# A change to a kernel

A Trainium2 kernel in raw Bass. Each change is traced through the code before it is run; then its result is given, and at the end why.

## The inputs

The reference program's inputs, by name, type and shape:

~~~text
L0_attn_x: float32 [8, 512, 128]
L0_attn_Wqkv: float32 [384, 128]
L0_attn_Wo: float32 [128, 128]
L0_attn_log_xi: float32 [16]
L0_attn_pi_gate_logit: float32 [16]
L0_attn_e_gate_logit: float32 [16]
L0_ffn_wqkv: float32 [2, 128, 1536]
L0_ffn_q_scale: float32 [2, 64]
L0_ffn_k_scale: float32 [2, 64]
L0_ffn_wo: float32 [2, 512, 128]
L0_ffn_ln_g: float32 [2, 128]
L0_ffn_ln_b: float32 [2, 128]
L0_ffn_w1: float32 [2, 128, 682]
L0_ffn_b1: float32 [2, 682]
L0_ffn_w2: float32 [2, 341, 128]
L0_ffn_b2: float32 [2, 128]
~~~

## The kernel

This version passes the check below. Parts that the changes do not touch are left out, as marked.

~~~python
from contextlib import ExitStack
import concourse.bass as bass
from concourse import mybir
F32 = mybir.dt.float32
BF16 = mybir.dt.bfloat16
I32 = mybir.dt.int32
ALU = mybir.AluOpType
ACT = mybir.ActivationFunctionType
AX = mybir.AxisListType
P = 128
SEQS, TOK, DM = 8, 512, 128
NT = TOK // P
AH, AD = 16, 8
PAIRS = AH // 2
LAYERS, FH, FD = 2, 8, 64
CH = FH // 2
WIN = 64
HID = int(DM * 4 * 2 / 3)
HCH = [(j * P, min(P, HID - j * P)) for j in range((HID + P - 1) // P)]
LNS = 2 + LAYERS
Q_PARTS, K_PARTS = (0, 0, 1, 1, 0, 2), (0, 1, 0, 1, 2, 0)
DECAY_ROW = len(Q_PARTS) * AD
MAX_ROW = DECAY_ROW + 6
K_SCORE, K_SHIFTED = MAX_ROW, MAX_ROW + 3
RSQRT_MAGIC = 0x5F3759DF
NEWTON = 3
RSQRT_STEPS = 2 + 3 * NEWTON
SECTION = {0: (0, 512), 1: (512, 384), 3: (896, 128), 2: (1024, 256)}
PT_COLS = 1280
PASS = [((0,), 0, 512), ((1, 3), 512, 512), ((2,), 1024, 256)]
GROUP = 4
GROUPS = AH // GROUP
ST_UNITS = len(PASS) * GROUP
A_SPREAD = 7
A_PROJ = 9
A_S = 22
S_UNITS = AH * NT
A_MAXT = A_S + S_UNITS // 2 + 1
A_ST = A_MAXT + 5
A_TAIL = A_ST + GROUPS * ST_UNITS
A_TICKS = A_TAIL + 17
F_RSQRT, F_QKT, F_ATT = 11, 13, 18
F_WO = F_ATT + 13
F_LN = F_WO + 2
F_MLP = F_LN + 7
F_LAYER = F_MLP + 7
F_TICKS = LAYERS * F_LAYER + 3
def merged():
    a = [0.3] * A_TICKS
    for k in range(S_UNITS // 2):
        a[A_S + k] = 0.7
    for k in range(GROUPS * ST_UNITS):
        a[A_ST + k] = 0.8
    f = [0.5] * F_TICKS
    for l in range(LAYERS):
        for k in range(1, 13):
            f[F_LAYER * l + k] = 1.5
        for k in range(13):
            f[F_LAYER * l + F_ATT + k] = 3.5
        for k in (F_WO, F_MLP, F_MLP + 1, F_MLP + 5):
            f[F_LAYER * l + k] = 3.0
    at = []
    for who, cost in (("A", a), ("F", f)):
        done, total = 0.0, sum(cost)
        for k, c in enumerate(cost):
            at.append((done / total, who, k))
            done += c
    return [(who, k) for _, who, k in sorted(at)]
def build(nc, x, consts, a_w, a_vec, f_w, f_vec, out):
    (ident_d, causal_d, band_d, posfreq_d, pos_d, sign_d, rope_d) = consts
    (awqk_d, awv_d, awo_d) = a_w
    (pi_gate_d, log_xi_d, e_gate_d) = a_vec
    (wqkv_d, wo_d, w1_d, w2_d) = f_w
    (qkscale_d, ln_gb_d, b1_d, b2_d) = f_vec
    with ExitStack() as ctx:
        def sb(name, shape, dt=F32):
            return ctx.enter_context(nc.sbuf_tensor(name, shape, dt))
        ident = sb("ident", [P, P])
        ident_b = sb("ident_b", [P, P], BF16)
        causal = sb("causal", [P, 2, P], BF16)
        band = sb("band", [P, 2, P], BF16)
        mean_w = sb("mean_w", [P, P])
        awqk = sb("awqk", [P, 4, P])
        awv = sb("awv", [P, P])
# ... lines 85 to 87 left out
        w1 = sb("w1", [P, LAYERS, 2 * HID])
        w2 = sb("w2", [P, LAYERS, len(HCH), P])
        ln_gb = sb("ln_gb", [P, LAYERS, 2])
        b1 = sb("b1", [P, LAYERS, 2, len(HCH)])
        b2 = sb("b2", [P, LAYERS])
        a_rot = sb("a_rot", [P, 4, TOK])
# ... lines 94 to 96 left out
        sign = sb("sign", [P, 1])
        dec = sb("dec", [AH, 8])
        x_in = sb("x_in", [P, NT, DM])
        xT = sb("xT", [P, TOK])
# ... lines 101 to 105 left out
        part = sb("part", [P, 2, 3, TOK], BF16)
        qP = sb("qP", [P, PAIRS, TOK], BF16)
        kP = sb("kP", [P, PAIRS, TOK], BF16)
        negm = sb("negm", [P, NT, 2, PAIRS])
        negm_r = sb("negm_r", [P, NT, 2, PAIRS])
# ... lines 111 to 138 left out
        qT = sb("qT", [P, CH, TOK])
        kT = sb("kT", [P, CH, WIN + TOK])
        v_own = sb("v_own", [P, NT, FH, FD + 1])
        v_cross = sb("v_cross", [P, NT, FH, FD + 1])
        nm = sb("nm", [P, 2, CH])
        rlf = sb("rlf", [P, 2, CH])
# ... lines 145 to 147 left out
        ps = ctx.enter_context(nc.psum_tensor("ps", [P, 8, 512], F32))
        F_BANKS = 5
        def fbank(n):
            return ps[:, 3 + n % F_BANKS, :]
        per_round = {}
        def sem(name, per):
            s = ctx.enter_context(nc.semaphore(name))
            per_round[id(s)] = per
            return s
        def after(s, rnd, n):
            return rnd * per_round[id(s)] + n
# ... lines 159 to 164 left out
        xT_ps = sem("xT_ps", 1)
        xT_sb = sem("xT_sb", 1)
        a_ln_mean = sem("a_ln_mean", 2)
        a_ln_cent = sem("a_ln_cent", 2)
        a_ln_sq = sem("a_ln_sq", 2)
        a_ln_var = sem("a_ln_var", 2)
        a_ln_rsqrt = sem("a_ln_rsqrt", 2 * RSQRT_STEPS)
        a_ln_spread = sem("a_ln_spread", 2)
        a_ln_out = sem("a_ln_out", 2)
        a_proj = sem("a_proj", 5)
        a_prod = sem("a_prod", 4)
        a_rot_sum = sem("a_rot_sum", 2)
        a_hi = sem("a_hi", 2)
        a_rest = sem("a_rest", 2)
        a_mid = sem("a_mid", 2)
        a_lo = sem("a_lo", 2)
        a_packed = sem("a_packed", 16 * 4 * len(Q_PARTS))
        a_v = sem("a_v", 1)
        a_s = sem("a_s", S_UNITS)
        a_max = sem("a_max", S_UNITS)
        a_maxparts = sem("a_maxparts", 4)
        a_maxT = sem("a_maxT", 1)
        a_maxT_sb = sem("a_maxT_sb", 1)
        a_max_in = sem("a_max_in", 32)
        a_st = sem("a_st", GROUPS * ST_UNITS)
        a_exp = sem("a_exp", GROUPS * ST_UNITS)
        a_pv = sem("a_pv", GROUPS)
        a_o_sb = sem("a_o_sb", GROUPS)
        a_oT = sem("a_oT", GROUPS)
        a_rl = sem("a_rl", GROUPS)
        a_norm = sem("a_norm", GROUPS)
        a_oN_T = sem("a_oN_T", 1)
        a_oA = sem("a_oA", 1)
        a_y = sem("a_y", 1)
        a_x1 = sem("a_x1", 1)
        res_kept = sem("res_kept", 1)
        f_shift = sem("f_shift", 4)
        f_proj = sem("f_proj", 3 * NT)
# ... lines 203 to 212 left out
        f_v = sem("f_v", NT)
        f_v_cross = sem("f_v_cross", 32)
        f_s = sem("f_s", 2 * NT)
        f_max = sem("f_max", 2 * NT)
# ... lines 217 to 269 left out
        def ring_bank(what):
            return ps[:, ring_at[what] % 2, :]
        MERGED = merged()
        ALONE_A = [("A", k) for k in range(A_TICKS)]
        ALONE_F = [("F", k) for k in range(F_TICKS)]
        N_CONST = 16 * (16 + 6 * LAYERS)
        block = ctx.enter_context(nc.Block())
        @block.sync
        def _(sp):
# ... lines 279 to 296 left out
            for side, (dst, row0) in enumerate(((qP, DECAY_ROW), (kP, DECAY_ROW + 3))):
                for par in range(2):
                    for p3 in range(3):
                        row = 64 * par + row0 + p3
                        sp.dma_start(dst[row:row + 1, :, :],
                                     part[PAIRS * par:PAIRS * par + PAIRS, side, p3, :]).then_inc(decay_in, 16)
            sp.wait_ge(decay_in, 16 * 12)
            def pack(i):
                for side, (dst, order) in enumerate(((qP, Q_PARTS), (kP, K_PARTS))):
                    sp.wait_ge(a_lo, after(a_lo, i, side + 1))
                    sp.wait_ge(a_mid, after(a_mid, i, side + 1))
                    sp.wait_ge(a_hi, after(a_hi, i, side + 1))
                    for par in range(2):
                        for seg, p3 in enumerate(order):
                            row = 64 * par + AD * seg
                            sp.dma_start(dst[row:row + AD, :, :],
                                         part[64 * par:64 * par + 64, side, p3, :]).then_inc(a_packed, 16)
            def pack_max(i):
                sp.wait_ge(a_maxT_sb, after(a_maxT_sb, i, 1))
                for par in range(2):
                    row = 64 * par + MAX_ROW
                    sp.dma_start(qP[row:row + 3, :, :], mT[3 * PAIRS * par:3 * PAIRS * (par + 1), :]).then_inc(a_max_in, 16)
            with sp.Fori(0, SEQS - 1) as i:
                pack(i)
# ... lines 321 to 356 left out
        def _(act):
# ... lines 358 to 367 left out
            def attention(k, i):
                if k == 1:
                    act.wait_ge(xT_ps, after(xT_ps, i, 1))
                    act.copy(xT[:], ps[:, 0, :]).then_inc(xT_sb, 1)
                if k == 4:
                    act.wait_ge(a_ln_cent, after(a_ln_cent, i, 1))
# ... lines 374 to 377 left out
                if k == A_PROJ + 3:
                    act.wait_ge(a_proj, after(a_proj, i, 5))
                    act.copy(vA[:, :, :, 0:AD], ps[:, 2, :].rearrange("p (t h d) -> p t h d", t=NT, h=AH)).then_inc(a_v, 1)
                if k == A_PROJ + 4:
                    act.wait_ge(a_rest, after(a_rest, i, 1))
# ... lines 383 to 388 left out
                if k == A_MAXT + 1:
                    act.wait_ge(a_maxT, after(a_maxT, i, 1))
                    act.copy(mT[:], ps[0:6 * PAIRS, 0, :]).then_inc(a_maxT_sb, 1)
                m = k - A_ST
                if 1 <= m <= GROUPS * ST_UNITS:
# ... lines 394 to 401 left out
                if n == 2 and 1 <= g <= GROUPS:
                    act.wait_ge(a_pv, after(a_pv, i, g))
                    if g >= 2:
                        act.wait_ge(a_oT, after(a_oT, i, g - 1))
                    act.copy(oP[:], ps[:, 2, :]).then_inc(a_o_sb, 1)
                if k == A_TAIL + 7:
                    act.wait_ge(a_oN_T, after(a_oN_T, i, 1))
                    act.copy(oA[:], ps[:, 2, :]).then_inc(a_oA, 1)
                if k == A_TAIL + 12:
                    act.wait_ge(a_ln_cent, after(a_ln_cent, i, 2))
                    act.activation(sq[:], xf[:], ACT.Square).then_inc(a_ln_sq, 1)
            def layers(k, i):
                l, k = divmod(k, F_LAYER)
                lay = i * LAYERS + l
                if l == LAYERS:
# ... lines 417 to 424 left out
                    u = k - 2
                    act.wait_ge(f_proj, after(f_proj, lay, u + 1))
                    if u >= 2:
                        act.wait_ge(f_ss, after(f_ss, lay, u - 1))
                    act.activation(sqf[:, u % 2, :], fbank(u), ACT.Square).then_inc(f_sq, 1)
                if 2 + 2 * NT <= k < 2 + 3 * NT:
                    u = k - 2
                    t = u - 2 * NT
                    act.wait_ge(f_proj, after(f_proj, lay, u + 1))
                    act.copy(v_own[:, t, :, 0:FD], fbank(u).rearrange("p (h d) -> p h d", h=FH)).then_inc(f_v, 1)
                if F_QKT < k <= F_QKT + NT:
                    for u in (2 * (k - F_QKT) - 2, 2 * (k - F_QKT) - 1):
                        act.wait_ge(f_qkT, after(f_qkT, lay, u + 1))
                        t = u % NT
                        dst = qT[:, :, P * t:P * t + P] if u < NT else kT[:, :, WIN + P * t:WIN + P * t + P]
                        act.copy(dst, fbank(3 * NT + u).rearrange("p (c q) -> p c q", c=CH)).then_inc(f_qkT_sb, 1)
                if k == F_QKT + 2:
                    act.wait_ge(f_v, after(f_v, lay, NT))
                    act.dma_start(v_cross[0:WIN, :, :, :], v_own[0:WIN, :, :, :]).then_inc(f_v_cross, 16)
                    act.dma_start(v_cross[WIN:P, 1:NT, :, :], v_own[WIN:P, 0:NT - 1, :, :]).then_inc(f_v_cross, 16)
                v = k - F_ATT
                if 1 <= v <= 2 * NT:
                    w = v - 1
                    act.wait_ge(f_shifted, after(f_shifted, lay, w + 1))
                    act.activation(ex[:, w % 2], ex[:, w % 2], ACT.Exp).then_inc(f_exp, 1)
                if 2 <= v < 2 + 2 * NT:
                    w = v - 2
                    act.wait_ge(f_pT, after(f_pT, lay, w + 1))
                    if w >= 2:
                        act.wait_ge(f_o, after(f_o, lay, w - 1))
                    act.copy(pTf[:, w % 2], fbank(2).rearrange("p (c q) -> p c q", c=CH)).then_inc(f_pT_sb, 1)
                if 6 <= v < 6 + 2 * NT and v % 2 == 0:
                    t = (v - 6) // 2
                    act.wait_ge(f_oT, after(f_oT, lay, t + 1))
                    act.copy(oT[:, :, P * t:P * t + P], fbank(4).rearrange("p (c q) -> p c q", c=CH)).then_inc(f_oT_sb, 1)
                if k == F_LN + 2:
                    act.wait_ge(f_ln_cent, after(f_ln_cent, lay, 1))
                    act.activation(sqf[:, 0, :], nT[:], ACT.Square).then_inc(f_ln_sq, 1)
                if k == F_MLP + 2:
                    for j, (_, w) in enumerate(HCH):
                        act.wait_ge(f_w1, after(f_w1, lay, j + 1))
                        act.activation(gel[0:w, j, :], fbank(3 + j)[0:w], ACT.Gelu, bias=b1[0:w, l, 1, j:j + 1]).then_inc(f_gelu, 1)
            for who, k in ALONE_A:
                attention(k, 0)
            with act.Fori(0, SEQS - 1) as i:
                for who, k in MERGED:
                    if who == "A":
                        attention(k, i + 1)
                    else:
                        layers(k, i)
            for who, k in ALONE_F:
                layers(k, SEQS - 1)
            act.wait_ge(y_out, 16 * (SEQS + 1))
        @block.vector
        def _(dve):
            pd = pre_dve
            cnt = [0]
            def link(ins):
                cnt[0] += 1
                ins.then_inc(pd, 1)
                dve.wait_ge(pd, cnt[0])
# ... lines 486 to 503 left out
            TWO_PI = 6.283185307179586
# ... lines 505 to 540 left out
            def a_products(i, units):
                for u in units:
                    dve.wait_ge(a_proj, after(a_proj, i, u + 1))
                    dve.tensor_tensor(prod[:, u, :], ps[:, (u + 1) % 3, :], a_rot[:, u, :], ALU.mult).then_inc(a_prod, 1)
            def a_rotated(i, side):
                dve.wait_ge(a_prod, after(a_prod, i, 2 * side + 2))
                dve.tensor_tensor(rot[:, side, :], prod[:, 2 * side, :], prod[:, 2 * side + 1, :], ALU.add).then_inc(a_rot_sum, 1)
            def a_remainder(i, side):
                dve.wait_ge(a_hi, after(a_hi, i, side + 1))
                dve.tensor_tensor(rot[:, side, :], rot[:, side, :], part[:, side, 0, :], ALU.subtract).then_inc(a_rest, 1)
            def a_lowest(i, side):
                dve.wait_ge(a_mid, after(a_mid, i, side + 1))
                dve.tensor_tensor(part[:, side, 2, :], rot[:, side, :], part[:, side, 1, :], ALU.subtract).then_inc(a_lo, 1)
            def attention(k, i, first):
                for n, (t0, src, dst) in enumerate(((0, xT, xn), (A_TAIL + 8, x1T, xf))):
                    if k == t0 + 3:
                        dve.wait_ge(a_ln_mean, after(a_ln_mean, i, n + 1))
                        if n and not first:
                            dve.wait_ge(f_mid, after(f_mid, (i - 1) * LAYERS, 1))
                        dve.tensor_tensor(dst[:], src[:], ps[:, 1, :], ALU.subtract).then_inc(a_ln_cent, 1)
                    if k == t0 + 6:
                        dve.wait_ge(a_ln_var, after(a_ln_var, i, n + 1))
                        dve.tensor_scalar(rstd[:, 0, :], ps[:, 1, 0:NT], 1e-5, None, ALU.add).then_inc(a_ln_rsqrt, 1)
                        rsqrt(dve, rstd[:, 1, :], rstd[:, 0, :], rstd[:, 2, :], a_ln_rsqrt, i, n * RSQRT_STEPS)
                    if k == t0 + 8:
                        dve.wait_ge(a_ln_spread, after(a_ln_spread, i, n + 1))
                        dve.wait_ge(a_ln_sq, after(a_ln_sq, i, n + 1))
                        dve.tensor_tensor(dst[:], dst[:], ps[:, 0, :], ALU.mult).then_inc(a_ln_out, 1)
                if k == A_PROJ + 1:
                    a_products(i, (0, 1))
                    a_rotated(i, 0)
                    a_products(i, (2,))
                if k == A_PROJ + 3:
                    a_remainder(i, 0)
                    a_products(i, (3,))
                    a_rotated(i, 1)
                if k == A_PROJ + 5:
                    a_lowest(i, 0)
                    a_remainder(i, 1)
                if k == A_PROJ + 7:
                    a_lowest(i, 1)
                if A_S <= k < A_S + S_UNITS // 2:
                    for u in (2 * (k - A_S), 2 * (k - A_S) + 1):
                        h, t = divmod(u, NT)
                        dve.wait_ge(a_s, after(a_s, i, u + 1))
                        dve.tensor_reduce(negm[:, t, h % 2, h // 2:h // 2 + 1], ps[:, u % 3, 0:P * (t + 1)], AX.X,
                                          ALU.max, negate=True).then_inc(a_max, 1)
                if k == A_MAXT - 1:
                    dve.wait_ge(a_max, after(a_max, i, S_UNITS))
                    dve.tensor_copy(negm_p[:, :, :, 0, :], negm[:]).then_inc(a_maxparts, 1)
                    dve.wait_ge(a_maxparts, after(a_maxparts, i, 1))
                    dve.tensor_tensor(negm_r[:], negm[:], negm_p[:, :, :, 0, :], ALU.subtract).then_inc(a_maxparts, 1)
                    dve.wait_ge(a_maxparts, after(a_maxparts, i, 2))
                    dve.tensor_copy(negm_p[:, :, :, 1, :], negm_r[:]).then_inc(a_maxparts, 1)
                    dve.wait_ge(a_maxparts, after(a_maxparts, i, 3))
                    dve.tensor_tensor(negm_p[:, :, :, 2, :], negm_r[:], negm_p[:, :, :, 1, :], ALU.subtract).then_inc(a_maxparts, 1)
                g, n = divmod(k - A_ST, ST_UNITS)
                if n == 5 and 1 <= g <= GROUPS:
                    g -= 1
                    dve.wait_ge(a_oT, after(a_oT, i, g + 1))
                    acc = ring_bank(("oT", g)).rearrange("p (t h d) -> p t h d", t=NT, h=GROUP)
                    dve.reciprocal(rl[:, g % 2], acc[:, :, :, AD]).then_inc(a_rl, 1)
                    dve.wait_ge(a_rl, after(a_rl, i, g + 1))
                    dve.tensor_tensor(oN[:, :, GROUP * g:GROUP * (g + 1), :], acc[:, :, :, 0:AD],
                                      rl[:, g % 2].unsqueeze(3).broadcast_to([P, NT, GROUP, AD]), ALU.mult).then_inc(a_norm, 1)
                if k == A_TAIL + 9:
                    dve.wait_ge(a_y, after(a_y, i, 1))
                    if not first:
                        dve.wait_ge(res_kept, after(res_kept, i - 1, 1))
                    dve.tensor_tensor(x1T[:], xT[:], ps[:, 0, :], ALU.add).then_inc(a_x1, 1)
            def shift(src):
                dve.tensor_copy(hT[0:64, :], src[0:64, :]).then_inc(f_shift, 1)
                dve.tensor_copy(hT[64:P, 1:TOK], src[64:P, 0:TOK - 1]).then_inc(f_shift, 1)
            def layers(k, i):
                l, k = divmod(k, F_LAYER)
                lay = i * LAYERS + l
                if l == LAYERS:
# ... lines 618 to 621 left out
                    return
                src = xf if l == 0 else cur
                if k == 0:
                    if l == 0:
                        dve.wait_ge(a_ln_out, after(a_ln_out, i, 2))
                    else:
                        dve.wait_ge(f_next, after(f_next, lay - 1, 1))
                    shift(src)
# ... lines 630 to 633 left out
                if 3 <= k < 3 + 2 * NT:
# ... lines 635 to 637 left out
                    dve.tensor_reduce(ss[:, 0, u, :], sqf[:, u % 2, :].rearrange("p (h d) -> p h d", h=FH),
                                      AX.X, ALU.add).then_inc(f_ss, 1)
                    if u >= 2:
                        dve.wait_ge(f_rope, after(f_rope, lay, u - 1))
# ... lines 642 to 650 left out
                if k == F_RSQRT:
                    dve.wait_ge(f_ss, after(f_ss, lay, 2 * NT))
                    flat = [ss[:, n].rearrange("p u h -> p (u h)") for n in range(3)]
                    dve.tensor_scalar(flat[0], flat[0], 1e-24, None, ALU.max).then_inc(f_rsqrt, 1)
                    rsqrt(dve, flat[1], flat[0], flat[2], f_rsqrt, lay, 0)
                if F_RSQRT < k <= F_RSQRT + NT:
# ... lines 657 to 676 left out
                if 0 <= v < 2 * NT:
                    dve.wait_ge(f_s, after(f_s, lay, v + 1))
                    sc = fbank(v % 2).rearrange("p (c k) -> p c k", c=CH)
                    dve.tensor_reduce(nm[:, v % 2], sc, AX.X, ALU.max, negate=True).then_inc(f_max, 1)
                    dve.wait_ge(f_max, after(f_max, lay, v + 1))
                    if v >= 2:
# ... lines 683 to 702 left out
                for j, (_, w) in enumerate(HCH):
                    if k == F_MLP + (3, 3, 4)[j]:
                        dve.wait_ge(f_w1, after(f_w1, lay, len(HCH) + j + 1))
                        dve.wait_ge(f_gelu, after(f_gelu, lay, j + 1))
                        dve.scalar_tensor_tensor(hid[0:w, j, :], fbank(3 + len(HCH) + j)[0:w], b1[0:w, l, 0, j:j + 1],
# ... lines 708 to 722 left out
        def _(pe):
            def transpose4(bank, src):
                for t in range(4):
                    last = pe.transpose(bank[:, P * t:P * t + P], src(t), ident[:])
                return last
            def variance(bank, squares):
                for t in range(NT):
                    last = pe.matmul(bank[:, t:t + 1], squares[:, P * t:P * t + P], mean_w[:, 0:1], start=True, stop=True)
                return last
            def spread(bank, y):
                for t in range(NT):
                    last = pe.matmul(bank[:, P * t:P * t + P], y[:, 1, t:t + 1].broadcast_to([P, P]), ident[:],
                                     start=True, stop=True)
                return last
# ... lines 737 to 739 left out
            def a_ring_free(i, what):
                n = ring_at[what]
                if n >= 2:
                    kind, m = ring[n - 2]
                    if kind == "st":
                        pe.wait_ge(a_exp, after(a_exp, i, m + 1))
                    else:
                        pe.wait_ge(a_norm, after(a_norm, i, m + 1))
            def a_values(i, g, j):
                col, w = SECTION[j]
                unit = [n for n, (tiles, _, _) in enumerate(PASS) if j in tiles][0]
                pe.wait_ge(a_exp, after(a_exp, i, ST_UNITS * g + GROUP * (unit + 1)))
                if j == 0 and g:
                    pe.wait_ge(a_o_sb, after(a_o_sb, i, g))
                for hh in range(GROUP):
                    last = pe.matmul(ps[32 * hh:32 * hh + 32, 2, P * j:TOK], vA[:, j, GROUP * g + hh, :],
                                     pT[:, hh, col:col + w], start=(j == 0), stop=(j == 2))
                if j == 2:
                    last.then_inc(a_pv, 1)
            def attention(k, i, first):
                if k == 0:
                    pe.wait_ge(x_loaded, after(x_loaded, i, 16))
                    if not first:
                        pe.wait_ge(a_ln_out, after(a_ln_out, i - 1, 2))
                    transpose4(ps[:, 0, :], lambda t: x_in[:, t, :]).then_inc(xT_ps, 1)
                for n, (t0, src) in enumerate(((0, xT), (A_TAIL + 8, x1T))):
                    if k == t0 + 2:
                        if n:
                            pe.wait_ge(a_x1, after(a_x1, i, 1))
                        else:
                            pe.wait_ge(xT_sb, after(xT_sb, i, 1))
                        pe.matmul(ps[:, 1, :], mean_w[:], src[:], start=True, stop=True).then_inc(a_ln_mean, 1)
                    if k == t0 + 5:
                        pe.wait_ge(a_ln_sq, after(a_ln_sq, i, n + 1))
                        variance(ps[:, 1, :], sq).then_inc(a_ln_var, 1)
                    if k == t0 + A_SPREAD:
                        pe.wait_ge(a_ln_rsqrt, after(a_ln_rsqrt, i, (n + 1) * RSQRT_STEPS))
                        spread(ps[:, 0, :], rstd).then_inc(a_ln_spread, 1)
                if k == A_PROJ:
                    pe.wait_ge(a_ln_out, after(a_ln_out, i, 1))
                    for u in range(3):
                        pe.matmul(ps[:, (u + 1) % 3, :], awqk[:, u, :], xn[:], start=True, stop=True).then_inc(a_proj, 1)
                if k == A_PROJ + 2:
                    pe.wait_ge(a_prod, after(a_prod, i, 2))
                    pe.matmul(ps[:, 1, :], awqk[:, 3, :], xn[:], start=True, stop=True).then_inc(a_proj, 1)
                    for t in range(NT):
                        last = pe.matmul(ps[:, 2, P * t:P * t + P], xn[:, P * t:P * t + P], awv[:], start=True, stop=True)
                    last.then_inc(a_proj, 1)
                if A_S <= k < A_S + S_UNITS // 2:
                    if k == A_S:
                        pe.wait_ge(a_packed, after(a_packed, i, 16 * 4 * len(Q_PARTS)))
                        pe.wait_ge(a_v, after(a_v, i, 1))
                    for u in (2 * (k - A_S), 2 * (k - A_S) + 1):
                        h, t = divmod(u, NT)
                        if u >= 3:
                            pe.wait_ge(a_max, after(a_max, i, u - 2))
                        rows = slice(64 * (h % 2), 64 * (h % 2) + K_SCORE)
                        pe.matmul(ps[:, u % 3, 0:P * (t + 1)], qP[rows, h // 2, P * t:P * t + P],
                                  kP[rows, h // 2, 0:P * (t + 1)], start=True, stop=False)
                        pe.matmul(ps[:, u % 3, P * t:P * t + P], ident_b[:], causal[:, 0, :],
                                  start=False, stop=True).then_inc(a_s, 1)
                if k == A_MAXT:
                    pe.wait_ge(a_maxparts, after(a_maxparts, i, 4))
                    for t in range(NT):
                        last = pe.matmul(ps[0:6 * PAIRS, 0, P * t:P * t + P], negm_p[:, t].rearrange("p a m h -> p (a m h)"),
                                         ident_b[:], start=True, stop=True)
                    last.then_inc(a_maxT, 1)
                m = k - A_ST
                g, n = divmod(m, ST_UNITS)
                if 0 <= m < GROUPS * ST_UNITS:
                    if m == 0:
                        pe.wait_ge(a_max_in, after(a_max_in, i, 32))
                    a_ring_free(i, ("st", m))
                    h = GROUP * g + n % GROUP
                    rows = slice(64 * (h % 2), 64 * (h % 2) + K_SHIFTED)
                    off = 0
                    for c, j in enumerate(PASS[n // GROUP][0]):
                        w = SECTION[j][1]
                        bank = ring_bank(("st", m))
                        pe.matmul(bank[:, off:off + w], kP[rows, h // 2, P * j:P * j + P], qP[rows, h // 2, P * j:TOK],
                                  start=(c == 0), stop=False, skip_group_check=True)
                        last = pe.matmul(bank[:, off:off + P], ident_b[:], causal[:, 1, :], start=False, stop=True,
                                         skip_group_check=True)
                        off += w
                    last.then_inc(a_st, 1)
                if n == 1 and 1 <= g <= GROUPS:
                    a_values(i, g - 1, 2)
# ... lines 827 to 832 left out
                if k == A_TAIL + 6:
                    pe.wait_ge(a_norm, after(a_norm, i, GROUPS))
                    transpose4(ps[:, 2, :], lambda t: oN[:, t].rearrange("p h d -> p (h d)")).then_inc(a_oN_T, 1)
                if k == A_TAIL + 8:
                    pe.wait_ge(a_oA, after(a_oA, i, 1))
                    pe.matmul(ps[:, 0, :], awo[:], oA[:], start=True, stop=True).then_inc(a_y, 1)
            def layers(k, i):
                l, k = divmod(k, F_LAYER)
                lay = i * LAYERS + l
                if l == LAYERS:
# ... lines 843 to 846 left out
                if 1 <= k < 1 + 3 * NT:
# ... lines 848 to 855 left out
                    pe.matmul(fbank(u), hT[:, P * t:P * t + P], wqkv[:, l, CH * P * kind:CH * P * (kind + 1)],
                              start=True, stop=True).then_inc(f_proj, 1)
                if F_QKT <= k < F_QKT + NT:
                    for u in (2 * (k - F_QKT), 2 * (k - F_QKT) + 1):
# ... lines 860 to 877 left out
                if 3 <= v < 3 + 2 * NT:
                    w = v - 3
                    t, par = divmod(w, 2)
                    pe.wait_ge(f_pT_sb, after(f_pT_sb, lay, w + 1))
                    if w == 0:
                        pe.wait_ge(f_v_cross, after(f_v_cross, lay, 32))
                    else:
                        pe.wait_ge(f_norm, after(f_norm, lay, w))
                    for c in range(CH):
                        h = 2 * c + par
                        cols = slice((FD + 1) * c, (FD + 1) * (c + 1))
                        pe.matmul(fbank(3)[0:64, cols], pTf[:, w % 2, c, 0:64], v_cross[:, t, h, :],
                                  start=True, stop=True, skip_group_check=True)
                        last = pe.matmul(fbank(3)[64:P, cols], pTf[:, w % 2, c, 64:P], v_own[:, t, h, :],
                                         start=True, stop=True, skip_group_check=True)
                    last.then_inc(f_o, 1)
                if 5 <= v < 5 + 2 * NT and v % 2:
                    t = (v - 5) // 2
                    pe.wait_ge(f_norm, after(f_norm, lay, 2 * t + 2))
                    if t:
                        pe.wait_ge(f_oT_sb, after(f_oT_sb, lay, t))
                    transpose4(fbank(4), lambda c: oS[:, t % 2, 2 * c:2 * c + 2, :].rearrange("p h d -> p (h d)")).then_inc(f_oT, 1)
                if 0 <= v < 2 * NT:
                    t, par = divmod(v, 2)
                    if v == 0:
                        pe.wait_ge(f_qkT_sb, after(f_qkT_sb, lay, 2 * NT))
                    if v >= 2:
                        pe.wait_ge(f_shifted, after(f_shifted, lay, v - 1))
                    bank = fbank(v % 2)
                    rows = slice(64 * par, 64 * par + 64)
                    pe.matmul(bank.rearrange("p (c k) -> p c k", c=CH), ident_b[:],
                              band[:, 0 if t else 1, :].unsqueeze(1).broadcast_to([P, CH, P]),
                              start=True, stop=False, skip_group_check=True)
                    for c in range(CH):
                        q0 = P * t
                        even, odd = bank[0:64, P * c:P * c + P], bank[64:P, P * c:P * c + P]
                        pe.matmul(even[:, 0:64], qT[rows, c, q0:q0 + 64], kT[rows, c, q0 + 64:q0 + 128],
                                  start=False, stop=True, skip_group_check=True)
                        pe.matmul(even[:, 64:128], qT[rows, c, q0:q0 + 64], kT[rows, c, q0:q0 + 64],
                                  start=False, stop=True, skip_group_check=True)
                        last = pe.matmul(odd, qT[rows, c, q0 + 64:q0 + 128], kT[rows, c, q0 + 64:q0 + 192],
                                         start=False, stop=True, skip_group_check=True)
                    last.then_inc(f_s, 1)
                if k == F_WO:
                    pe.wait_ge(f_oT_sb, after(f_oT_sb, lay, NT))
                    for c in range(CH):
                        last = pe.matmul(fbank(0), wo[:, l, c, :], oT[:, c, :], start=(c == 0), stop=(c == CH - 1))
                    last.then_inc(f_wo, 1)
                if k == F_LN:
                    pe.wait_ge(f_shift, after(f_shift, lay, 4))
                    pe.matmul(fbank(1), mean_w[:], hT[:], start=True, stop=True).then_inc(f_ln_mean, 1)
                if k == F_LN + 3:
                    pe.wait_ge(f_ln_sq, after(f_ln_sq, lay, 1))
                    variance(fbank(1), sqf[:, 0, :]).then_inc(f_ln_var, 1)
                if k == F_LN + 5:
                    pe.wait_ge(f_ln_rsqrt, after(f_ln_rsqrt, lay, RSQRT_STEPS))
                    spread(fbank(2), rstd_f).then_inc(f_ln_spread, 1)
                for n, j, when in ((0, 0, 0), (0, 1, 0), (0, 2, 0), (1, 0, 1), (1, 1, 1), (1, 2, 3)):
                    if k == F_MLP + when:
# ... lines 937 to 940 left out
                        if (n, j) == (1, 2):
                            pe.wait_ge(f_gelu, after(f_gelu, lay, 1))
                        pe.matmul(fbank(3 + len(HCH) * n + j)[0:w], w1[:, l, j0:j0 + w], nT[:],
                                  start=True, stop=True).then_inc(f_w1, 1)
                if k == F_MLP + 5:
                    pe.wait_ge(f_hid, after(f_hid, lay, len(HCH)))
                    for j, (_, w) in enumerate(HCH):
                        last = pe.matmul(fbank(4), w2[0:w, l, j, :], hid[0:w, j, :], start=(j == 0), stop=(j == len(HCH) - 1))
                    last.then_inc(f_w2, 1)
            for who, k in ALONE_A:
                attention(k, 0, True)
            with pe.Fori(0, SEQS - 1) as i:
                for who, k in MERGED:
                    if who == "A":
                        attention(k, i + 1, False)
                    else:
                        layers(k, i)
            for who, k in ALONE_F:
                layers(k, SEQS - 1)
def kernel(L0_attn_x, L0_attn_Wqkv, L0_attn_Wo, L0_attn_log_xi, L0_attn_pi_gate_logit,
           L0_attn_e_gate_logit, L0_ffn_wqkv, L0_ffn_q_scale, L0_ffn_k_scale, L0_ffn_wo,
           L0_ffn_ln_g, L0_ffn_ln_b, L0_ffn_w1, L0_ffn_b1, L0_ffn_w2, L0_ffn_b2):
    import math
    import numpy as np
    import concourse.bacc as bacc
    from concourse.bass_utils import run_bass_kernel_spmd
    f32 = np.float32
    rows = np.arange(P)
    par, dim, pair = rows // 64, (rows % 64) // PAIRS, rows % PAIRS
    head = 2 * pair + par
    order = np.array([2 * p + a for a in range(2) for p in range(PAIRS)])
    neg = f32(-1e30)
    q_, k_ = np.arange(P)[:, None], np.arange(P)[None, :]
    causal = np.stack([np.where(k_ <= q_, f32(0), neg), np.where(k_ >= q_, f32(0), neg)], 1).astype(f32)
    a, b = np.arange(WIN)[:, None], np.arange(WIN)[None, :]
    own, before = np.where(b <= a, f32(0), neg), np.where(b >= a, f32(0), neg)
    none = np.full((WIN, WIN), neg)
    band = np.stack([np.block([[own, before], [before, own]]), np.block([[own, none], [before, own]])], 1).astype(f32)
    kfrac = np.arange(0, AD, 2, dtype=f32) / f32(AD)
    inv = (f32(math.pi) ** (f32(1.0) - kfrac)).astype(f32)
    pos = np.arange(TOK, dtype=f32)
    posfreq = (pos[None, :] * inv[dim // 2][:, None]).astype(f32)
    sign = np.where(dim % 2 == 0, f32(-1), f32(1)).astype(f32)[:, None]
    half = np.arange(0, FD, 2, dtype=f32)
    inv_freq = (f32(1.0) / (f32(10000.0) ** (half / f32(FD)))).astype(f32)
    freqs = (pos[:, None] * inv_freq[None, :]).astype(f32)
    freqs = np.concatenate([freqs, freqs], -1).astype(np.float64)
    base = (half + f32(0.4 * FD)) / f32(1.4 * FD)
    power = (pos - f32(TOK // 2)) / f32(WIN // 2)
    scale = (base[None, :] ** power[:, None]).astype(f32)
    scale = np.concatenate([scale, scale], -1).astype(np.float64)
    rsign = np.where(np.arange(FD) < FD // 2, -1.0, 1.0)
    cos, sin = np.cos(freqs), np.sin(freqs) * rsign
    rope = np.stack([8.0 * cos * scale, 8.0 * sin * scale, cos / scale, sin / scale]).astype(f32)
    rope = rope.reshape(4, NT, P, FD).transpose(2, 0, 1, 3)
    W = np.asarray(L0_attn_Wqkv)
    at = head * AD + dim
    swapped = head * AD + (dim ^ 1)
    awqk = np.stack([W[at].T, W[swapped].T, W[DM + at].T, W[DM + swapped].T], 1)
    b1 = np.zeros((LAYERS, P, 2, len(HCH)), f32)
    for j, (j0, w) in enumerate(HCH):
        for s in range(2):
            b1[:, :w, s, j] = np.asarray(L0_ffn_b1)[:, HID * s + j0:HID * s + j0 + w]
    qk = np.stack([np.asarray(L0_ffn_q_scale), np.asarray(L0_ffn_k_scale)], 1)
    arrays = {
        "x": np.asarray(L0_attn_x),
        "ident": np.eye(P, dtype=f32), "causal": causal, "band": band, "posfreq": posfreq,
        "pos": np.broadcast_to(pos, (AH, TOK)), "sign": sign, "rope": rope,
        "awqk": awqk, "awv": W[2 * DM:].T, "awo": np.asarray(L0_attn_Wo).T,
        "pi_gate": np.asarray(L0_attn_pi_gate_logit)[head][:, None],
# ... lines 1011 to 1013 left out
        "w2": np.asarray(L0_ffn_w2), "qkscale": np.broadcast_to(qk[None], (P,) + qk.shape),
        "ln_gb": np.stack([np.asarray(L0_ffn_ln_g).T, np.asarray(L0_ffn_ln_b).T], 2), "b1": b1,
        "b2": np.asarray(L0_ffn_b2).T,
    }
    arrays = {f"in_{k}": np.ascontiguousarray(v) for k, v in arrays.items()}
    nc = bacc.Bacc("TRN2", target_bir_lowering=False, num_devices=1)
    d = {k[3:]: nc.dram_tensor(k, v.shape, mybir.dt.from_np(v.dtype), kind="ExternalInput").ap()
         for k, v in arrays.items()}
    out = nc.dram_tensor("out", (SEQS, TOK, DM), F32, kind="ExternalOutput").ap()
# ... lines 1023 to 1030 left out
~~~

## The check

Each version is built for the chip and then run in the instruction-level simulator with its race detector on. The run must end, and the outputs must be finite and agree with the reference within bounds. A version can fail by a data race, a semaphore race, a deadlock, NaN or inf, wrong values, a read of memory that it has not written, or a refusal by the build. The simulator fills memory that was never written with NaN and refuses most reads of bytes that still belong to an earlier tile.

## Change 1, to the kernel above

~~~diff
--- before.py
+++ after.py
@@ -33,9 +33,13 @@
 ST_UNITS = len(PASS) * GROUP
 A_SPREAD = 7
 A_PROJ = 9
-A_S = 22
-S_UNITS = AH * NT
-A_MAXT = A_S + S_UNITS // 2 + 1
+A_S = A_PROJ + 13
+S_SLOTS = [slot for h in range(0, AH, 2)
+           for slot in (((h, 3, 0),), ((h, 2, 0), (h, 0, 384)), ((h + 1, 3, 0),),
+                        ((h + 1, 2, 0), (h + 1, 0, 384)), ((h, 1, 0), (h + 1, 1, 256)))]
+SLOTS_PAIR = len(S_SLOTS) // PAIRS
+S_MAXIMA = [7 * (n // SLOTS_PAIR) + (1, 3, 4, 6, 7)[n % SLOTS_PAIR] for n in range(len(S_SLOTS))]
+A_MAXT = A_S + len(S_SLOTS) + 1
 A_ST = A_MAXT + 5
 A_TAIL = A_ST + GROUPS * ST_UNITS
 A_TICKS = A_TAIL + 17
@@ -45,25 +49,32 @@
 F_MLP = F_LN + 7
 F_LAYER = F_MLP + 7
 F_TICKS = LAYERS * F_LAYER + 3
+W_A, W_PACK, W_S, W_MAXT, W_ST = 0.9, 2.5, 0.8, 1.0, 0.8
+W_F, W_PROJ, W_ATT, W_MLP = 1.0, 1.5, 3.5, 2.0
+A_UNTIL = 0.97
 def merged():
-    a = [0.3] * A_TICKS
-    for k in range(S_UNITS // 2):
-        a[A_S + k] = 0.7
+    a = [W_A] * A_TICKS
+    for k in range(A_PROJ + 7, A_S + 1):
+        a[k] = W_PACK
+    for k in range(len(S_SLOTS)):
+        a[A_S + 1 + k] = W_S
+    for k in range(A_MAXT, A_ST + 1):
+        a[k] = W_MAXT
     for k in range(GROUPS * ST_UNITS):
-        a[A_ST + k] = 0.8
-    f = [0.5] * F_TICKS
+        a[A_ST + 1 + k] = W_ST
+    f = [W_F] * F_TICKS
     for l in range(LAYERS):
         for k in range(1, 13):
-            f[F_LAYER * l + k] = 1.5
+            f[F_LAYER * l + k] = W_PROJ
         for k in range(13):
-            f[F_LAYER * l + F_ATT + k] = 3.5
+            f[F_LAYER * l + F_ATT + k] = W_ATT
         for k in (F_WO, F_MLP, F_MLP + 1, F_MLP + 5):
-            f[F_LAYER * l + k] = 3.0
+            f[F_LAYER * l + k] = W_MLP
     at = []
-    for who, cost in (("A", a), ("F", f)):
+    for who, cost, until in (("A", a, A_UNTIL), ("F", f, 1.0)):
         done, total = 0.0, sum(cost)
         for k, c in enumerate(cost):
-            at.append((done / total, who, k))
+            at.append((until * done / total, who, k))
             done += c
     return [(who, k) for _, who, k in sorted(at)]
 def build(nc, x, consts, a_w, a_vec, f_w, f_vec, out):
@@ -180,8 +191,8 @@
         a_lo = sem("a_lo", 2)
         a_packed = sem("a_packed", 16 * 4 * len(Q_PARTS))
         a_v = sem("a_v", 1)
-        a_s = sem("a_s", S_UNITS)
-        a_max = sem("a_max", S_UNITS)
+        a_s = sem("a_s", len(S_SLOTS))
+        a_max = sem("a_max", S_MAXIMA[-1])
         a_maxparts = sem("a_maxparts", 4)
         a_maxT = sem("a_maxT", 1)
         a_maxT_sb = sem("a_maxT_sb", 1)
@@ -440,8 +451,8 @@
                         act.copy(dst, fbank(3 * NT + u).rearrange("p (c q) -> p c q", c=CH)).then_inc(f_qkT_sb, 1)
                 if k == F_QKT + 2:
                     act.wait_ge(f_v, after(f_v, lay, NT))
-                    act.dma_start(v_cross[0:WIN, :, :, :], v_own[0:WIN, :, :, :]).then_inc(f_v_cross, 16)
-                    act.dma_start(v_cross[WIN:P, 1:NT, :, :], v_own[WIN:P, 0:NT - 1, :, :]).then_inc(f_v_cross, 16)
+                    act.dma_start(v_cross[WIN:P, :, :, :], v_own[0:WIN, :, :, :]).then_inc(f_v_cross, 16)
+                    act.dma_start(v_cross[0:WIN, 1:NT, :, :], v_own[WIN:P, 0:NT - 1, :, :]).then_inc(f_v_cross, 16)
                 v = k - F_ATT
                 if 1 <= v <= 2 * NT:
                     w = v - 1
@@ -579,14 +590,20 @@
                     a_remainder(i, 1)
                 if k == A_PROJ + 7:
                     a_lowest(i, 1)
-                if A_S <= k < A_S + S_UNITS // 2:
-                    for u in (2 * (k - A_S), 2 * (k - A_S) + 1):
-                        h, t = divmod(u, NT)
-                        dve.wait_ge(a_s, after(a_s, i, u + 1))
-                        dve.tensor_reduce(negm[:, t, h % 2, h // 2:h // 2 + 1], ps[:, u % 3, 0:P * (t + 1)], AX.X,
+                if A_S <= k < A_S + len(S_SLOTS):
+                    n = k - A_S
+                    bank = ps[:, n % 3, :]
+                    pair = n // SLOTS_PAIR
+                    dve.wait_ge(a_s, after(a_s, i, n + 1))
+                    if n % SLOTS_PAIR == SLOTS_PAIR - 1:
+                        dve.tensor_reduce(negm[:, 1, :, pair], bank.rearrange("p (a k) -> p a k", a=2), AX.X,
                                           ALU.max, negate=True).then_inc(a_max, 1)
+                    else:
+                        for h, t, off in S_SLOTS[n]:
+                            dve.tensor_reduce(negm[:, t, h % 2, pair:pair + 1], bank[:, off:off + P * (t + 1)], AX.X,
+                                              ALU.max, negate=True).then_inc(a_max, 1)
                 if k == A_MAXT - 1:
-                    dve.wait_ge(a_max, after(a_max, i, S_UNITS))
+                    dve.wait_ge(a_max, after(a_max, i, S_MAXIMA[-1]))
                     dve.tensor_copy(negm_p[:, :, :, 0, :], negm[:]).then_inc(a_maxparts, 1)
                     dve.wait_ge(a_maxparts, after(a_maxparts, i, 1))
                     dve.tensor_tensor(negm_r[:], negm[:], negm_p[:, :, :, 0, :], ALU.subtract).then_inc(a_maxparts, 1)
@@ -785,19 +802,21 @@
                     for t in range(NT):
                         last = pe.matmul(ps[:, 2, P * t:P * t + P], xn[:, P * t:P * t + P], awv[:], start=True, stop=True)
                     last.then_inc(a_proj, 1)
-                if A_S <= k < A_S + S_UNITS // 2:
-                    if k == A_S:
+                if A_S <= k < A_S + len(S_SLOTS):
+                    n = k - A_S
+                    if n == 0:
                         pe.wait_ge(a_packed, after(a_packed, i, 16 * 4 * len(Q_PARTS)))
                         pe.wait_ge(a_v, after(a_v, i, 1))
-                    for u in (2 * (k - A_S), 2 * (k - A_S) + 1):
-                        h, t = divmod(u, NT)
-                        if u >= 3:
-                            pe.wait_ge(a_max, after(a_max, i, u - 2))
+                    if n >= 3:
+                        pe.wait_ge(a_max, after(a_max, i, S_MAXIMA[n - 3]))
+                    bank = ps[:, n % 3, :]
+                    for h, t, off in S_SLOTS[n]:
                         rows = slice(64 * (h % 2), 64 * (h % 2) + K_SCORE)
-                        pe.matmul(ps[:, u % 3, 0:P * (t + 1)], qP[rows, h // 2, P * t:P * t + P],
-                                  kP[rows, h // 2, 0:P * (t + 1)], start=True, stop=False)
-                        pe.matmul(ps[:, u % 3, P * t:P * t + P], ident_b[:], causal[:, 0, :],
-                                  start=False, stop=True).then_inc(a_s, 1)
+                        pe.matmul(bank[:, off:off + P * (t + 1)], qP[rows, h // 2, P * t:P * t + P],
+                                  kP[rows, h // 2, 0:P * (t + 1)], start=True, stop=False, skip_group_check=True)
+                        last = pe.matmul(bank[:, off + P * t:off + P * t + P], ident_b[:], causal[:, 0, :],
+                                         start=False, stop=True, skip_group_check=True)
+                    last.then_inc(a_s, 1)
                 if k == A_MAXT:
                     pe.wait_ge(a_maxparts, after(a_maxparts, i, 4))
                     for t in range(NT):
@@ -911,9 +930,7 @@
                     for c in range(CH):
                         q0 = P * t
                         even, odd = bank[0:64, P * c:P * c + P], bank[64:P, P * c:P * c + P]
-                        pe.matmul(even[:, 0:64], qT[rows, c, q0:q0 + 64], kT[rows, c, q0 + 64:q0 + 128],
-                                  start=False, stop=True, skip_group_check=True)
-                        pe.matmul(even[:, 64:128], qT[rows, c, q0:q0 + 64], kT[rows, c, q0:q0 + 64],
+                        pe.matmul(even, qT[rows, c, q0:q0 + 64], kT[rows, c, q0:q0 + 128],
                                   start=False, stop=True, skip_group_check=True)
                         last = pe.matmul(odd, qT[rows, c, q0 + 64:q0 + 128], kT[rows, c, q0 + 64:q0 + 192],
                                          start=False, stop=True, skip_group_check=True)
@@ -975,7 +992,7 @@
     a, b = np.arange(WIN)[:, None], np.arange(WIN)[None, :]
     own, before = np.where(b <= a, f32(0), neg), np.where(b >= a, f32(0), neg)
     none = np.full((WIN, WIN), neg)
-    band = np.stack([np.block([[own, before], [before, own]]), np.block([[own, none], [before, own]])], 1).astype(f32)
+    band = np.stack([np.block([[before, own], [before, own]]), np.block([[none, own], [before, own]])], 1).astype(f32)
     kfrac = np.arange(0, AD, 2, dtype=f32) / f32(AD)
     inv = (f32(math.pi) ** (f32(1.0) - kfrac)).astype(f32)
     pos = np.arange(TOK, dtype=f32)
~~~

### Trace

1. The hunks in order.
- Constants: `A_S` written as `A_PROJ + 13`; `S_UNITS` goes; `S_SLOTS`, `SLOTS_PAIR`, `S_MAXIMA` arrive; `A_MAXT` is recomputed.
- `merged()`: new weights, and A's times scaled by `A_UNTIL`.
- Semaphores: `a_s` and `a_max` get new per-round counts.
- ACT queue: the two `v_cross` DMAs swap destination halves.
- DVE: score maxima run slot by slot into `negm`, from banks 0 to 2.
- PE attention: two score units may share a bank.
- PE layers: two `even` matmuls become one of 128 columns.
- Host: the `band` blocks of the even rows are swapped.

2. Constants. Each even h gives five slots: (h,3) with 512 columns; (h,2) at 0 with 384 plus (h,0) at 384 with 128; the same two for h+1; then (h,1) at 0 and (h+1,1) at 256, each 256 wide. No slot exceeds 512 fp32, one bank. Units per pair are 1+2+1+2+2 = 8, which is two heads by `NT` = 4. There are 40 slots and `SLOTS_PAIR` = 5. `A_MAXT` = 22+40+1 = 63, `A_ST` = 68, `A_TAIL` = 116, `A_TICKS` = 133. The weight writes stop at index `A_ST + 48` = 116, inside the list.

3. Maxima counts. DVE issues 1, 2, 1, 2, 1 reductions per pair, cumulatively 1, 3, 4, 6, 7, as in `S_MAXIMA`. The last entry is 7·7+7 = 56, and `sem("a_max", S_MAXIMA[-1])` agrees. `a_s` gets one increment per slot, 40, also in agreement. `A_MAXT - 1` = 62 lies one tick after the last slot tick, 61, and waits for 56.

4. Bank reuse. For n = 3, bank 0, PE waits `S_MAXIMA[0]` = 1, the one reduction of slot 0. For n = 4, bank 1, it waits 3, both reductions of slot 1. For n = 22, bank 1, it waits `S_MAXIMA[19]` = 28, the end of pair 3. For n = 39 it waits `S_MAXIMA[36]` = 50, both reductions of slot 36 (pair 7, second slot, 49+1 being slot 35). That label needs checking.

5. Correction to step 4: slot 35 is position 0 of pair 7 and gives 50; slot 36 is position 1 and gives 52. So n = 39 waits 52, which covers slot 36 in bank 0, and 39 % 3 = 0. The ring is closed by `a_max, S_MAXIMA[n - 3]`.

6. First uses of the three banks. Is the projection data consumed? `a_packed` follows `a_lo` for both sides, which follows `a_rotated(i, 1)` and therefore four products from banks 0 and 1. Bank 2 is released by `a_v`. Both waits remain under `if n == 0`.

7. Does the second group's `start=True` destroy the first group? In slot 1, (h,2) writes 0:384, and its causal matmul adds at 256:384. Only then does (h,0) start. The Trainium skill's PSUM page says that such a start clears bits over the bank, not data, and the first group has no accumulation left. The second group sets bits on 384:512, and its causal matmul adds there. The groups are sequential and their columns disjoint.

8. Slot 4 mixes contraction rows 0:54 and 64:118 in one bank. Two row tiles writing one bank at once would collide, by that same page. Between them stands the causal matmul with `ident_b[:]`, a contraction of all 128 rows. It needs every row group, so the second score matmul does not run alongside the first; the TensorE page of the Trainium skill also gives MATMULs as starting and completing in program order. The single `last.then_inc(a_s, 1)` is therefore sufficient for DVE.

9. DVE operands. In the last slot `bank.rearrange(..., a=2)` is [P, 2, 256], and `negm[:, 1, :, pair]` is [P, 2]. Offset 0 is the even head, parity 0; offset 256 is parity 1. The others write `negm[:, t, h % 2, pair:pair + 1]` from `off:off + P*(t+1)`, the matmul's own range. All 64 columns of `negm` are written each round. There is one PSUM input each.

10. Later banks. `A_MAXT` on PE waits `a_maxparts` 4, behind all 56 maxima, before writing bank 0. The first `st` units wait `a_max_in`, which follows the ACT copy of bank 0. Bank 1 is free by the same chain.

11. Can the new order deadlock? Every engine runs one `MERGED`, and all costs are positive, so A ticks and F ticks each keep their order. The printed A waits on F are `f_mid` for layer 0 and `res_kept`. Tick `A_TAIL + 11` falls near 0.92 of the iteration, far beyond the first F layer, which ends near one half. `res_kept`'s increment is in a left-out line; its order cannot be read. `A_TAIL + 9` moves to about 0.91 from roughly 0.96, still late.

12. Sliding window scores. `kT` has a `WIN` pad, so `kT[q0:q0+128]` is tokens q0−64 to q0+63: previous block first, own second. The new even rows of `band` are `[before, own]`, and for tile 0 `[none, own]`. Odd rows are unchanged. The band matmul with `start=True` sets bits on all 512 columns first, so the 128-column matmul adds.

13. Values. `pTf` rows 0:64 are now the previous block and 64:128 the own one. The DMAs put `v_own[0:WIN]` at rows `WIN:P`, and the previous tile's upper half at rows `0:WIN` of tiles 1 to 3. These match, and the DMA destinations are disjoint. The denominator column `FD` travels with them. PE still waits `f_v_cross` 32.

14. Who writes `v_cross[0:WIN, 0]`? Neither DMA does. Earlier the uncovered region was `v_cross[WIN:P, 0]`, so some left-out line had to fill that. The matmul for t = 0 reads all 128 rows; weights there are exp of about −1e30, zero, but zero times an unwritten NaN is NaN. If the left-out fill covers the whole tile or tile column, this closes; if it covers only the upper half, a read of unwritten memory follows. The deciding line is left out, and the diff does not touch it.

15. WAR on `v_cross` next layer: the DMAs wait `f_v` of that layer, whose copies follow `f_proj` matmuls issued on PE after the earlier value matmuls. The half swap changes nothing in that chain.

16. Weighing. Counts, banks and key order all agree on the printed lines. The riskiest new access is `v_cross[:, t, h, :]` at t = 0, rows 0:64, whose initial fill is unseen; no printed line shows a failure. Of the new PSUM accesses, the shared slot is closed by `pe.wait_ge(a_max, after(a_max, i, S_MAXIMA[n - 3]))`. The forecast is a pass, with a read of unwritten memory as the main alternative.

Verdict before the run: it passes the check (chance of passing: 70 in 100).

### Result

The version failed with a data race.

~~~text
PsumBankConflict: PSUM bank conflict (core 0): PE WRITE(ps) and the earlier PE WRITE(ps) both use PSUM bank 1, partitions 0-31, and nothing orders them: the earlier instruction is PE instruction #34 and engine PE is only synchronized with PE instructions through #27. PSUM collision: two Tensor Engine matmuls from different row tiles (stationary operands at SBUF partitions 0 and 64, tiling mode 64x128) write the same PSUM bank quadrant (partitions 0-127 and 0-127) without ordering. The PE array runs different row tiles of one tiling mode concurrently; on trn2 this is NRT error 1004 (PSUM_COLLISION) at 4 or more fp32 columns per matmul and silently wrong sums at 1-2 columns.
Prior Instruction I-3122 :  PE Matmult wait:S[a_max]>=3 out=[dt.float32@ps_set+512:[[4096, 128], [1, 256]]] in=[dt.bfloat16@kP_set:[[4096, 54], [1, 256]], dt.bfloat16@qP_set+128:[[4096, 54], [1, 128]]] start_tensor_calc=True stop_tensor_calc=False tile_size=(64, 128) tile_position=(0, 0) 
Current Instruction I-3124 :  PE Matmult out=[dt.float32@ps_set+768:[[4096, 128], [1, 256]]] in=[dt.bfloat16@kP_set+262144:[[4096, 54], [1, 256]], dt.bfloat16@qP_set+262272:[[4096, 54], [1, 128]]] start_tensor_calc=True stop_tensor_calc=False tile_size=(64, 128) tile_position=(64, 0) 
~~~

## Trying a fix

The message names two PE score matmuls into PSUM bank 1: the earlier, PE #34, writes 256 columns from element 512 with operands at partition 0; the current one writes 256 from 768 with operands at partition 64. The wait `a_max>=3` is `S_MAXIMA[1]`, so n = 4: slot `((h, 1, 0), (h + 1, 1, 256))`, new in the change. Even h takes rows 0:54, odd takes 64:118: two row tiles, one bank. Step 8 saw this hazard but counted the intervening causal matmul and program order as an ordering; PE is synchronized only through #27. A repair must keep both units on one row tile or wait between them. Packing h with h + 2 needs no wait and leaves all counts unchanged. The other shared slots hold one head each.

~~~diff
--- before.py
+++ after.py
@@ -35,7 +35,7 @@
 A_PROJ = 9
 A_S = A_PROJ + 13
-S_SLOTS = [slot for h in range(0, AH, 2)
-           for slot in (((h, 3, 0),), ((h, 2, 0), (h, 0, 384)), ((h + 1, 3, 0),),
-                        ((h + 1, 2, 0), (h + 1, 0, 384)), ((h, 1, 0), (h + 1, 1, 256)))]
+S_SLOTS = [slot for h in range(AH) if h % 4 < 2
+           for slot in (((h, 3, 0),), ((h, 2, 0), (h, 0, 384)), ((h + 2, 3, 0),),
+                        ((h + 2, 2, 0), (h + 2, 0, 384)), ((h, 1, 0), (h + 2, 1, 256)))]
 SLOTS_PAIR = len(S_SLOTS) // PAIRS
 S_MAXIMA = [7 * (n // SLOTS_PAIR) + (1, 3, 4, 6, 7)[n % SLOTS_PAIR] for n in range(len(S_SLOTS))]
@@ -594,12 +594,12 @@
                     n = k - A_S
                     bank = ps[:, n % 3, :]
-                    pair = n // SLOTS_PAIR
+                    h = S_SLOTS[n][0][0]
                     dve.wait_ge(a_s, after(a_s, i, n + 1))
                     if n % SLOTS_PAIR == SLOTS_PAIR - 1:
-                        dve.tensor_reduce(negm[:, 1, :, pair], bank.rearrange("p (a k) -> p a k", a=2), AX.X,
+                        dve.tensor_reduce(negm[:, 1, h % 2, h // 2:h // 2 + 2], bank.rearrange("p (a k) -> p a k", a=2), AX.X,
                                           ALU.max, negate=True).then_inc(a_max, 1)
                     else:
                         for h, t, off in S_SLOTS[n]:
-                            dve.tensor_reduce(negm[:, t, h % 2, pair:pair + 1], bank[:, off:off + P * (t + 1)], AX.X,
+                            dve.tensor_reduce(negm[:, t, h % 2, h // 2:h // 2 + 1], bank[:, off:off + P * (t + 1)], AX.X,
                                               ALU.max, negate=True).then_inc(a_max, 1)
                 if k == A_MAXT - 1:
~~~

Heads h and h + 2 have equal parity, so every shared bank now sees one 64-row tile plus full-height causal matmuls. The first heads are 0, 1, 4, 5, 8, 9, 12, 13: still 40 slots and 56 maxima, and all 64 columns of `negm` are written. The joint maximum goes to two adjacent pair columns. What remains is hidden: the fill of `v_cross[0:WIN, 0]` and the merged order against `res_kept` rest on left-out lines. A pass is more likely. Chance of passing: 77 in 100.

The patched version passed the check.

The patched version passes, and the patch cures the fault: the two score matmuls of a shared slot now use one row tile. It was not run on a chip. The changed `negm` slices were tested only together with the new pairing. The sentence "A repair must keep both units on one row tile or wait between them" is too strict: a bank of its own for each unit, as before the change, would also end this conflict. The forecast's "every shared bank now sees one 64-row tile" holds per slot only: bank n % 3 still serves both parities, ordered by `a_max`.

## Why change 1 failed

The rule is in the message, and the Trainium skill's PSUM page agrees: different row tiles may not write one bank at the same time, and software must synchronise them. Before the change each unit had its own bank, and reuse waited on `a_max, after(a_max, i, u - 2)`.

Chip harm is unclear: no run on a chip is shown, so this case does not settle whether the full-height matmul between them keeps the second from overlapping the first there.

The trace in hindsight. Step 8 found the exact place and closed it wrongly: "It needs every row group, so the second score matmul does not run alongside the first". That treats a matmul in another tiling mode as a barrier, which neither the checker nor any line of the kernel supports.

Its second support, that MATMULs start and complete in program order, does not exclude overlap. The TensorE page's tiling part has matmuls of different row groups running concurrently, starting about 4 ns apart, and still finishing in order.

Step 16 then named a different access as the riskiest, and its sentence that the shared slot is closed by the wait on `S_MAXIMA[n - 3]` is false: that wait orders the slot behind the DVE reads of slot n - 3 and puts nothing between the slot's own two score matmuls. Step 6 also has a slip without effect: by `ps[:, (u + 1) % 3, :]` the four products read banks 1, 2, 0 and 1, not only 0 and 1, and bank 2 is still released by `a_v`. Step 11's "Every engine runs one `MERGED`" is too wide, also without effect: the sync queue's printed loop begins with `pack(i)`, not with a walk over `MERGED`.

The `v_cross` fill doubted in step 14 is not a fault that the check meets: the patched version leaves those DMAs as they are and passes.

To carry over. When a change packs two matmul groups into one PSUM bank, compare the start partitions of their stationary operands.
